# A change to a kernel

A Trainium2 kernel in raw Bass. Each change is traced through the code before it is run; then its result is given, and at the end why.

## The inputs

From the reference program:

~~~python
kernel_name = 'mk_decoder_postln_d2_seqx_r4_f7ab2e'
~~~

The reference program's inputs, by name, type and shape:

~~~text
x: float32 [8, 256, 512]
ctx_2048: float32 [8, 256, 512]
L0_attn_Wq: float32 [512, 512]
L0_attn_Wk: float32 [512, 512]
L0_attn_Wv: float32 [512, 512]
L0_attn_Wo: float32 [512, 512]
L0_xattn_ssm_kernel: float32 [32, 512]
L0_xattn_D: float32 [32]
L0_ffn_weight: float32 [512, 512]
L0_ffn_norm_weight: float32 [512]
L1_attn_Wqkv: float32 [8192, 512]
L1_attn_Wz: float32 [4096, 512]
L1_attn_Wb: float32 [32, 512]
L1_attn_Wa: float32 [32, 512]
L1_attn_conv_w: float32 [8192, 4]
L1_attn_dt_bias: float32 [32]
L1_attn_A_log: float32 [32]
L1_attn_norm_w: float32 [128]
L1_attn_Wout: float32 [512, 4096]
L1_xattn_decay: float32 [1, 16, 1]
L1_ffn_W1: float32 [2048, 512]
L1_ffn_W2: float32 [512, 2048]
~~~

## The kernel

This version passes the check below. Parts that the changes do not touch are left out, as marked.

~~~python
import numpy as np
from contextlib import ExitStack
import concourse.bass as bass
from concourse import mybir
F32 = mybir.dt.float32
F16 = mybir.dt.float16
BF16 = mybir.dt.bfloat16
ALU = mybir.AluOpType
ACT = mybir.ActivationFunctionType
AX = mybir.AxisListType
ENG = mybir.EngineType
P = 128
B, S, D = 8, 256, 512
TOK = B * S
NT = TOK // P
KC = D // P
class Signal:
    def __init__(self, sem, per=0, step=1):
        self.sem, self.per, self.step = sem, per, step
    def at(self, k, unit=0):
        return unit * (self.per * self.step) + k * self.step
# ... lines 22 to 34 left out
    def sb(self, name, shape, dt=F32):
        return self.ctx.enter_context(self.nc.sbuf_tensor(f"{self.stage}_{name}", shape, dt))
# ... lines 37 to 42 left out
class Ahead:
    def __init__(self, nc, stage, ctx, loads):
# ... lines 45 to 47 left out
        with nc.Block() as block:
            @block.sync
            def _(sp):
                for name, _, src in loads:
                    sp.dma_start(self.to[name][:, :, :], src).then_inc(self.loaded[name].sem, 16)
def make_consts(nc, ctx):
    ident = ctx.enter_context(nc.sbuf_tensor("ident", [P, P], F32))
    ident16 = ctx.enter_context(nc.sbuf_tensor("ident16", [P, P], F16))
    ready = Signal(ctx.enter_context(nc.semaphore("ident_ready")))
    with nc.Block() as block:
        @block.gpsimd
        def _(pool):
            nc.gpsimd.memset(ident[:, :], 0.0).then_inc(ready.sem, 1)
            pool.wait_ge(ready.sem, ready.at(1))
            nc.gpsimd.affine_select(out=ident[:, :], in_=ident[:, :], compare_op=ALU.not_equal, fill=1.0,
                                    base=0, pattern=[[-1, P]], channel_multiplier=1).then_inc(ready.sem, 1)
# ... lines 64 to 67 left out
def norm_stage(nc, X, name, guarded=False):
    with ExitStack() as ctx:
        pt = Parts(nc, name, ctx)
        sb = pt.sb
# ... lines 72 to 80 left out
        def _(dve):
# ... lines 82 to 103 left out
            if guarded:
# ... lines 105 to 107 left out
                ve.tensor_scalar(ov[:, :], ov[:, :], float(D), 1.0, ALU.mult, ALU.is_lt).then_inc(gd.sem, 1)
# ... lines 109 to 130 left out
        def _(act):
# ... lines 132 to 135 left out
            nc.scalar.activation(rs[:, :], t[:, :], ACT.Exp, scale=-0.5).then_inc(tab.sem, 1)
            act.wait_ge(shift.sem, shift.at(1))
            for i in range(BY_ACT):
                nc.scalar.activation(X[:, i, :], X[:, i, :], ACT.Identity, bias=nb[:, i:i + 1],
                                     scale=rs[:, i:i + 1]).then_inc(out.sem, 1)
# ... lines 141 to 144 left out
def attn_stage(nc, X, consts, x_dram, xT, WqT, WkT, WvT, WoT):
    with ExitStack() as ctx:
        pt = Parts(nc, "attn", ctx)
        sb, counter = pt.sb, pt.counter
        bank = pt.banks()
# ... lines 150 to 161 left out
        at = sb("at", [P, 2, D])
# ... lines 163 to 169 left out
        load = [counter(f"load{i}", 1, 16) for i in range(2)]
# ... lines 171 to 174 left out
        def _(sp):
            sp.dma_start(xt[:, 0, :, :], xT[:, :, 0:S]).then_inc(load[0].sem, 16)
            for n, src in zip("qkvo", (WqT, WkT, WvT, WoT)):
                sp.dma_start(W[n][:, :, :], src).then_inc(wl.sem, 16)
            sp.dma_start(X[:, :, :], x_dram).then_inc(xl.sem, 16)
            sp.dma_start(xt[:, 1, :, :], xT[:, :, S:2 * S]).then_inc(load[1].sem, 16)
            with nc.Fori(0, B // 2, engines=(ENG.SP,)) as bp:
                for par in range(2):
                    sp.wait_ge(g["proj"].sem, g["proj"].at(10, bp * 2 + par))
                    sp.dma_start(xt[:, par, :, :], xT[:, :, bass.ds((bp * 2 + par + 2) % B * S, S)])\
                        .then_inc(load[par].sem, 16)
            sp.wait_ge(load[0].sem, load[0].at(B // 2 + 1))
            sp.wait_ge(load[1].sem, load[1].at(B // 2 + 1))
# ... lines 188 to 199 left out
        def _(pe):
# ... lines 201 to 229 left out
                    pe.wait_ge(g["add"].sem, g["add"].at(2 - int(before[1]), n))
# ... lines 231 to 242 left out
            pe.wait_ge(load[0].sem, load[0].at(1))
# ... lines 244 to 252 left out
            with nc.Fori(0, B // 2, engines=(ENG.PE,)) as bp:
                for par in range(2):
# ... lines 255 to 275 left out
                        last.then_inc(g["sc"].sem, 1)
# ... lines 277 to 299 left out
                    for j in range(NJ + 2):
# ... lines 301 to 306 left out
                        for name in BEHIND.get(j, ()):
# ... lines 308 to 313 left out
                            else:
                                if i == 0:
                                    pe.wait_ge(load[1 - par].sem, load[1 - par].at(1, bp + par))
# ... lines 317 to 321 left out
        def _(act):
            sc = nc.scalar
            sc.preload_act_table(ACT.Exp)
            def take(i, bk, par, n0, n1):
# ... lines 326 to 328 left out
                if i < 8:
                    sc.activation(K2[:, par, i - 4, :], bk[:, 0:S], ACT.Copy).then_inc(g["kk"].sem, 1)
                else:
                    sc.activation(V2[:, par, i - 8, :], bk[:, :], ACT.Copy).then_inc(g["vv"].sem, 1)
            def acopy(qt, bk, n0, n1):
                act.wait_ge(g["att"].sem, g["att"].at(2 - qt, n1))
                act.wait_ge(g["wo"].sem, g["wo"].at(2 - qt, n0))
                sc.activation(aT[:, qt, :, :].rearrange("p a b -> p (a b)"), bk[:, :], ACT.Copy)\
# ... lines 337 to 341 left out
            with nc.Fori(0, B // 2, engines=(ENG.Activation,)) as bp:
                for par in range(2):
                    n0, n1 = bp * 2 + par, bp * 2 + par + 1
                    for j in range(NJ + 1):
# ... lines 346 to 357 left out
                        for i, h in enumerate(heads) if j < NJ else ():
                            last = sc.activation(pr[:, j % 2, i * nk:(i + 1) * nk], bank[j % 2][:, i * nk:(i + 1) * nk],
                                                 ACT.Exp, bias=nm[:, j, i:i + 1], scale=SC,
# ... lines 361 to 371 left out
        def _(dve):
# ... lines 373 to 394 left out
                ve.tensor_tensor(xx, xx, bk[:, :], ALU.add).then_inc(g["add"].sem, 1)
# ... lines 396 to 402 left out
            with nc.Fori(0, B // 2, engines=(ENG.DVE,)) as bp:
# ... lines 404 to 408 left out
                        dve.wait_ge(g["sc"].sem, g["sc"].at(j + 1, n1))
# ... lines 410 to 439 left out
CH, HR = 32, 8
HW = 12
PAIRS = B * 4 * HR + B * 4
PADK = P - 1 + D
def conv_stage(nc, X, consts, ahead, kpad, dskip, kp_dram):
    with ExitStack() as ctx:
        pt = Parts(nc, "conv", ctx)
        sb, counter = pt.sb, pt.counter
        bank = pt.banks()
# ... lines 449 to 452 left out
        T = sb("T", [P, 2, D])
# ... lines 454 to 457 left out
        ld, kst = counter("load", 0, 16), counter("kstore", 0, 16)
# ... lines 459 to 464 left out
        def rows(src, kc, head, first, *dims):
            v = src[:, kc, :].rearrange("p (b h r) -> p b h r", b=B, h=CH)[:, :, bass.ds(head, 1), first:HW]
            v = v.rearrange("p b h r -> p (b h) r")
            return bass.AP(v.tensor, v.offset, [list(v.ap[0]), list(v.ap[1])] + [list(d) for d in dims])
        def toeplitz(h):
            return bass.AP(kp_dram.tensor, h * PADK, [[1, P], [1, D]])
        @block.sync
        def _(sp):
# ... lines 473 to 479 left out
            with nc.Fori(0, CH // 2 - 1, engines=(ENG.SP,)) as hp:
# ... lines 481 to 486 left out
        def _(pool):
# ... lines 488 to 493 left out
            with nc.Fori(0, CH // 2, engines=(ENG.Pool,)) as hp:
# ... lines 495 to 505 left out
        def _(pe):
# ... lines 507 to 516 left out
            with nc.Fori(0, CH // 2, engines=(ENG.PE,)) as hp:
# ... lines 518 to 537 left out
        def _(act):
            for j in range(KC * 4):
                kc, tg = j // 4, j % 4
                act.wait_ge(xt.sem, xt.at(j + 1))
                dst = xT[:, kc, :].rearrange("p (t r) -> p t r", r=HW)[:, tg * 64:(tg + 1) * 64, :]
                src = bank[j % 4][:, :].rearrange("p (t r) -> p t r", r=HR)
                nc.scalar.activation(dst[:, :, 0:HR], src, ACT.Copy)
                nc.scalar.activation(dst[:, :, HR:HW], src[:, :, 0:HW - HR], ACT.Copy).then_inc(xc.sem, 1)
        @block.vector
        def _(dve):
# ... lines 548 to 553 left out
            with nc.Fori(0, CH // 2, engines=(ENG.DVE,)) as hp:
# ... lines 555 to 587 left out
def ffn0_stage(nc, X, consts, ahead, normw):
    with ExitStack() as ctx:
        pt = Parts(nc, "ffn0", ctx)
        sb, counter = pt.sb, pt.counter
        bank = pt.banks()
        ident = consts["ident"]
        w, wa, wq = ahead.to["W"], sb("wa", [P, KC, D]), sb("wq", [P, KC, D], BF16)
        gam = sb("gam", [P, D])
        xn = sb("xn", [P, NT, D])
        jk = sb("jk", [P, 2, D])
        ss, v, t, r = (sb(n, [P, NT]) for n in ("ss", "v", "t", "r"))
        mx = sb("mx", [P, NT])
        sc = sb("sc", [P, 8])
        xq = sb("xq", [P, 4, D], BF16)
        xqT = sb("xqT", [P, 4, KC, P], BF16)
        ib = sb("ib", [P, P], BF16)
        ld = counter("load", 0, 16)
        names = ("sq", "v", "tab", "nt", "xn", "xg", "mx", "gm", "ga", "sc", "w", "ws", "wsum", "q1", "q2", "tr",
# ... lines 606 to 620 left out
        def _(act):
            s_ = nc.scalar
            s_.preload_act_table(ACT.Ln)
            for i in range(NT):
                if i >= 2:
                    act.wait_ge(g["sq"].sem, g["sq"].at(i - 1))
                s_.activation(jk[:, i % 2, :], X[:, i, :], ACT.Square, accum_out=ss[:, i:i + 1])\
                    .then_inc(g["sq"].sem, 1)
# ... lines 629 to 631 left out
            s_.activation(r[:, :], t[:, :], ACT.Exp, scale=-0.5).then_inc(g["tab"].sem, 1)
            for i in range(NT):
# ... lines 634 to 636 left out
                s_.activation(xqT[:, i % 4, :, :].rearrange("p a b -> p (a b)"),
                              bank[i % 2][:, 0:256].bitcast(BF16), ACT.Copy).then_inc(g["tc"].sem, 1)
        @block.vector
        def _(dve):
# ... lines 641 to 644 left out
            dve.wait_ge(g["sq"].sem, g["sq"].at(NT))
            ve.tensor_scalar(v[:, :], ss[:, :], 1.0 / D, 1e-6, ALU.mult, ALU.add).then_inc(g["v"].sem, 1)
# ... lines 647 to 664 left out
            ve.tensor_scalar(sc[:, 5:6], sc[:, 4:5], 1.0 / (D * D), 1e-5, ALU.mult, ALU.max).then_inc(g["sc"].sem, 1)
            dve.wait_ge(g["sc"].sem, g["sc"].at(1))
            ve.reciprocal(sc[:, 6:7], sc[:, 5:6]).then_inc(g["sc"].sem, 1)
            dve.wait_ge(g["sc"].sem, g["sc"].at(2))
# ... lines 669 to 675 left out
            ve.tensor_scalar(sc[:, 1:2], sc[:, 1:2], 1e-5, None, ALU.max).then_inc(g["sc"].sem, 1)
            dve.wait_ge(g["sc"].sem, g["sc"].at(3))
            ve.reciprocal(sc[:, 2:3], sc[:, 1:2]).then_inc(g["sc"].sem, 1)
            dve.wait_ge(g["sc"].sem, g["sc"].at(4))
            ve.tensor_scalar(sc[:, 2:3], sc[:, 2:3], 127.0, None, ALU.mult).then_inc(g["sc"].sem, 1)
            ve.tensor_scalar(sc[:, 7:8], sc[:, 1:2], sc[:, 5:6], 1.0 / 127.0, ALU.mult, ALU.mult)\
                .then_inc(g["sc"].sem, 1)
            dve.wait_ge(g["sc"].sem, g["sc"].at(6))
# ... lines 684 to 699 left out
                                            ALU.add).then_inc(g["add"].sem, 1)
# ... lines 701 to 718 left out
                        pe.wait_ge(g["add"].sem, g["add"].at(j - 3))
# ... lines 720 to 723 left out
def decay_stage(nc, X, consts, ahead, dec):
    with ExitStack() as ctx:
        pt = Parts(nc, "decay", ctx)
        sb, counter = pt.sb, pt.counter
        bank = pt.banks()
# ... lines 729 to 732 left out
        sq, ms, dc, scn, tr, add = (counter(n) for n in ("sq", "ms", "dc", "scan", "tr", "add"))
# ... lines 734 to 743 left out
        def _(act):
            act.wait_ge(ahead.loaded["C"].sem, ahead.loaded["C"].at(1))
            for kc in range(KC):
                nc.scalar.activation(C[:, kc, :], C[:, kc, :], ACT.Square).then_inc(sq.sem, 1)
        @block.vector
        def _(dve):
# ... lines 750 to 752 left out
            for kc in range(KC):
# ... lines 754 to 757 left out
                dve.wait_ge(sq.sem, sq.at(kc + 1))
# ... lines 759 to 774 left out
def ffn1_stage(nc, X, consts, ahead):
    with ExitStack() as ctx:
        pt = Parts(nc, "ffn1", ctx)
        sb, counter = pt.sb, pt.counter
        bank = pt.banks()
# ... lines 780 to 783 left out
        w1q, w2q = sb("w1q", [P, KC, FF], BF16), sb("w2q", [P, FC, D], BF16)
        sc = sb("sc", [P, 8])
# ... lines 786 to 790 left out
        xf, xq = sb("xf", [P, 2, D]), sb("xq", [P, 2, D], BF16)
# ... lines 792 to 812 left out
        def _(act):
# ... lines 814 to 822 left out
            def scaled(m):
                act.wait_ge(g["mg"].sem, g["mg"].at(1))
                act.wait_ge(g["wsc"].sem, g["wsc"].at(2 * m + 2))
                for q in range(4):
                    s_.activation(quarter[q][m], quarter[q][m], ACT.Identity, bias=magic[:, :],
                                  scale=sc[:, 4 * m + 3:4 * m + 4]).then_inc(g["w1"].sem, 1)
# ... lines 829 to 832 left out
            def up(t):
                for n in range(NB):
# ... lines 835 to 837 left out
                    s_.activation(h[:, t % 2, n * 512:(n + 1) * 512], bank[n][:, :], ACT.Silu,
                                  scale=tok[:, 0, t:t + 1]).then_inc(g["sl"].sem, 1)
            def xcopy(t):
# ... lines 841 to 843 left out
                s_.activation(xqT[:, t % 2, :, :].rearrange("p a b -> p (a b)"),
                              bank[4][:, 0:256].bitcast(BF16), ACT.Copy).then_inc(g["xc"].sem, 1)
            for t in range(NT + 1):
# ... lines 847 to 850 left out
                if j >= 0:
                    for n in range(4):
# ... lines 853 to 855 left out
                        s_.activation(hqT[:, j % 2, 4 * n:4 * n + 4, :].rearrange("p a b -> p (a b)"),
                                      bank[5 + n % 2][:, 0:256].bitcast(BF16), ACT.Copy).then_inc(g["hc"].sem, 1)
        @block.vector
        def _(dve):
            ve = nc.vector
            def weight_scale(m):
# ... lines 862 to 870 left out
                ve.tensor_scalar(sc[:, 4 * m + 2:4 * m + 3], sc[:, 4 * m + 1:4 * m + 2], 1.0 / (D * FF), 1e-5,
# ... lines 872 to 884 left out
            def scales(part, t, src, m, sig):
# ... lines 886 to 933 left out
                                            ALU.add).then_inc(g["add"].sem, 1)
# ... lines 935 to 972 left out
                        pe.wait_ge(g["add"].sem, g["add"].at(1, j - 1))
# ... lines 974 to 979 left out
NKH, NVH, DK = 16, 32, 128
NU = NKH * 4
XS, WS = 16.0, 256.0
# ... lines 983 to 988 stand in the diff
AT = {job: i for i, (job, _) in enumerate(JOBS)}
QKV = {"q": 0, "k": 1, "v0": 2, "v1": 3}
OUT = (3, 4)
ROOM = [8, 7, 7, 6, 7, 8, 7, 8, 9, 6, 7, 6, 6, 99]
def fill_plan():
    todo = [(j, m) for j, (job, _) in enumerate(JOBS) for m in range(PIECES[job[0]])]
# ... lines 995 to 1003 left out
class Turn:
    def __init__(self, base, add):
        self.base, self.add = base, add
    def has(self, off):
# ... lines 1008 to 1024 stand in the diff
def delta_stage(nc, X, consts, WbaT, dtb, alog, Wqkv, Wz, Wout, convw, normw, gt_dram):
    with ExitStack() as ctx:
        pt = Parts(nc, "delta", ctx)
        sb, counter = pt.sb, pt.counter
        bank = pt.banks()
        ident, ident16 = consts["ident"], consts["ident16"]
# ... lines 1031 to 1038 stand in the diff
        st_c, cw = sb("st_c", [P, 16]), sb("cw", [P, 16])
        nw, nws = sb("nw", [P, 1]), sb("nws", [P, 1])
        cj = sb("cj", [P, NT, NVH])
        cju = sb("cju", [P, 4, 2])
        Gb = sb("Gb", [P, 2, 2, 512])
        EL = sb("EL", [P, 4, 384])
        mask_ge = sb("mask_ge", [P, 256])
        lev = sb("lev", [P, LEVELS, 64], F16)
        ones = sb("ones", [P, P])
        eps6 = sb("eps6", [P, 1])
# ... lines 1049 to 1054 stand in the diff
        Lt16 = sb("Lt16", [P, 2, 8, P], F16)
        Xi, XT = sb("Xi", [P, 8, P], F16), sb("XT", [P, 2, 8, P], F16)
        Ll16 = sb("Ll16", [P, 8, P], F16)
# ... lines 1058 to 1061 left out
        so, rr, lr, rn = (sb(n, [P, 8]) for n in ("so", "rr", "lr", "rn"))
        eq = sb("eq", [P, 4, 4])
        og = sb("og", [P, 8, P])
# ... lines 1065 to 1071 stand in the diff
            sv=7, u0=2, r=2, w=2, t16=1, t2=1, o=2,
            so=8, rr=1, lr=1, rn0=1, rn=4, ogs=8, og=2, ct=2, ch=2, cl=2,
        ).items():
            g[name] = counter(name, per)
        g_load = [counter(f"g_load{i}", 1, 16) for i in range(2)]
        w_load = {n: counter(f"load_{n}", 1, 16) for n in ("qkv", "z", "o", "c")}
        CHUNKS = {"qkv": 4, "z": 2, "o": 2}
        w_hi = {n: counter(f"high_{n}", c) for n, c in CHUNKS.items()}
        w_lo = {n: counter(f"low_{n}", c) for n, c in CHUNKS.items()}
# ... lines 1081 to 1093 left out
        ab = F[:, 0, :].rearrange("p (a b) -> p a b", b=NVH)
        rel = F[:, 1, :].rearrange("p (a b) -> p a b", b=NVH)
        ex = F[:, 2, :].rearrange("p (a b) -> p a b", b=NVH)
        lnn = F[:, 3, :].rearrange("p (a b) -> p a b", b=NVH)
# ... lines 1098 to 1113 left out
        def cw_tap(t, k):
            return cw[:, t * 4 + k:t * 4 + k + 1]
        def chunk(name, c, which):
# ... lines 1117 to 1124 stand in the diff
        heads = lambda bk: bk[:, :].rearrange("p (q d) -> p q d", q=4)
        flat = lambda t: t.rearrange("p a b -> p (a b)")
        block = ctx.enter_context(nc.Block())
        @block.sync
        def _(sp):
            sp.dma_start(wba, WbaT).then_inc(pro_d.sem, 16)
            sp.dma_start(dtr, dtb.partition_broadcast(P)).then_inc(pro_d.sem, 16)
            sp.dma_start(al0, alog.partition_broadcast(P)).then_inc(pro_d.sem, 16)
            sp.dma_start(nw[:, :], normw).then_inc(pro_d.sem, 16)
            loads = {"qkv": 0, "c": 0, "z": 0, "o": 0}
# ... lines 1135 to 1147 stand in the diff
                sp.dma_start(gt_dram[:, half * 1024:(half + 1) * 1024], GT).then_inc(pro_g.sem, 16)
            sp.wait_ge(pro_g.sem, pro_g.at(2))
            def load_g(u, kh):
                sp.dma_start(Gb[:, u % 2, :, :], gt_dram[bass.ds(kh % NKH * 2, 2), u * 512:u * 512 + 512]
# ... lines 1152 to 1157 stand in the diff
                    if it.has(4):
                        load_g(it.u(4), it.kh(4))
                if it.u(2) == 0 and it.has(2):
                    kh = it.kh(2)
                    sp.wait_ge(w_lo["qkv"].sem, w_lo["qkv"].at(4, kh))
# ... lines 1163 to 1180 stand in the diff
            gp = nc.gpsimd
            def by_sequencer():
                pool.sem_inc(passed.sem, 1)
# ... lines 1184 to 1188 left out
            gp.affine_select(out=mask_ge[:, 0:128], in_=mask_ge[:, 0:128], compare_op=ALU.is_ge, fill=-1e30,
                             base=0, pattern=[[1, 128]], channel_multiplier=-1).then_inc(pro["c"].sem, 1)
            gp.affine_select(out=tri, in_=ones[:, :], compare_op=ALU.is_ge, fill=0.0, base=0,
                             pattern=[[1, 128]], channel_multiplier=-1).then_inc(pro["c"].sem, 1)
            for lvl in range(LEVELS):
                s = 1 << lvl
                m = lev[:, lvl, :].rearrange("p (n s) -> p n s", s=s)
                gp.affine_select(out=m, in_=m, compare_op=ALU.is_ge, fill=0.0, base=-s,
# ... lines 1197 to 1199 left out
                gp.affine_select(out=m, in_=m, compare_op=ALU.is_ge, fill=0.0, base=2 * s - 1,
# ... lines 1201 to 1203 left out
                gp.affine_select(out=m, in_=m, compare_op=ALU.not_equal, fill=1.0, base=0,
# ... lines 1205 to 1211 left out
            def turn(it):
                def after(name, k, off):
                    if it.has(off):
                        pool.wait_ge(g[name].sem, g[name].at(k, it.n(off)))
                def unit_diagonal(c):
# ... lines 1217 to 1220 left out
                    gp.affine_select(out=diag, in_=diag, compare_op=ALU.not_equal, fill=1.0, base=0,
# ... lines 1222 to 1226 left out
                def gated(b_):
                    after("ogs", 4 * b_ + 4, -1)
                    if b_ == 0:
                        after("zsilu", 2, -1)
# ... lines 1231 to 1244 stand in the diff
                    gp.tensor_copy(right(Xi[:, :, :], 1), right(Pb[:, 0, :, :], 1)).then_inc(g["xir"].sem, 1)
                if it.has(2):
                    u, par = it.u(2), it.u(2) % 2
                    pool.wait_ge(g_load[par].sem, g_load[par].at(it.u(2) // 2 + 1, it.kh(2) * 2))
                    after("la", 6, 1)
                    for b_ in range(2):
                        gsrc = Gb[:, par, :, b_ * 256:(b_ + 1) * 256]
                        dst = EL[:, 2 * b_:2 * b_ + 2, :]
                        gp.tensor_tensor(dst[:, :, 0:256], gsrc[:, :, :], bc(mask_ge[:, :], 1, 2), ALU.add)\
                            .then_inc(g["gm"].sem, 1)
                        gp.tensor_tensor(dst[:, :, 256:384], gsrc[:, :, 128:256], bc(mask_ge[:, 0:128], 1, 2),
                                         ALU.add).then_inc(g["gm"].sem, 1)
                    gp.tensor_copy(cju[:, :, :], cj[:, 4 * u:4 * u + 4, bass.ds(it.kh(2) * 2, 2)])\
                        .then_inc(g["cju"].sem, 1)
                if it.has(1):
                    after("v", 2, 1)
# ... lines 1261 to 1266 stand in the diff
                    by_sequencer()
                    gp.tensor_tensor(Ll16[:, :, :].rearrange("p (q c) i -> p q c i", c=2)[:, :, c, :],
# ... lines 1269 to 1274 left out
                if it.has(2):
                    after("rk", 1, 2)
                    gp.tensor_tensor(F[:, 1, :], F[:, 1, :], rk[:, :], ALU.mult).then_inc(g["khat"].sem, 1)
# ... lines 1278 to 1283 left out
        def _(act):
            sc = nc.scalar
            sc.preload_act_table(ACT.Ln)
            for j in range(KC * 4):
                kc, tg = j // 4, j % 4
                act.wait_ge(pro["t"].sem, pro["t"].at(j + 1))
                sc.activation(xh[:, kc, tg * 512:(tg + 1) * 512], bank[j % 4][:, :], ACT.Copy, scale=XS)\
                    .then_inc(pro["xh"].sem, 1)
            act.wait_ge(pro_d.sem, pro_d.at(4))
            sc.activation(nal, al0, ACT.Exp).then_inc(pro["sp"].sem, 1)
            for n in range(2):
                act.wait_ge(pro["ws"].sem, pro["ws"].at(4 + 3 * n))
                sc.activation(ex, ab, ACT.Exp, scale=-1.0).then_inc(pro["sp"].sem, 1)
                act.wait_ge(pro["sp"].sem, pro["sp"].at(2 + 2 * n))
                sc.activation(lnn, ex, ACT.Ln, bias=1.0).then_inc(pro["sp"].sem, 1)
            def high(name, c, kh):
                act.wait_ge(w_load[name].sem, w_load[name].at(1, kh))
                sc.activation(chunk(name, c, 1), chunk(name, c, 0), ACT.Copy, scale=split_scale(name))\
                    .then_inc(w_hi[name].sem, 1)
            act.wait_ge(pro["cj"].sem, pro["cj"].at(1))
            for q in range(4):
# ... lines 1305 to 1307 left out
                sc.activation(GT[:, (q % 2) * 512:(q % 2 + 1) * 512], bank[2 + q][0:32, :], ACT.Copy)\
# ... lines 1309 to 1312 left out
            for name in ("qkv", "z"):
                for c in range(CHUNKS[name]):
                    high(name, c, 0)
            def turn(it):
                def after(name, k, off):
                    if it.has(off):
                        act.wait_ge(g[name].sem, g[name].at(k, it.n(off)))
# ... lines 1320 to 1341 left out
                def output_norm():
# ... lines 1343 to 1347 left out
                    sc.activation(rn[:, :], lr[:, :], ACT.Exp, scale=-0.5).then_inc(g["rn0"].sem, 1)
                def output_scaled(b_):
# ... lines 1350 to 1353 left out
                    for c in range(2):
                        for q in (2 * b_, 2 * b_ + 1):
                            m = 2 * q + c
                            sc.activation(og[:, m, :], bank[OUT[c]][:, q * P:(q + 1) * P], ACT.Copy,
                                          scale=rn[:, m:m + 1]).then_inc(g["ogs"].sem, 1)
                def output_high(h):
# ... lines 1360 to 1362 left out
                    after("wj", 4, -2)
                    sc.activation(flat(ch[:, 4 * h:4 * h + 4, :]), bank[OUT[h]][:, :], ACT.Copy, scale=XS)\
                        .then_inc(g["ch"].sem, 1)
                def level_x(lvl, off):
# ... lines 1367 to 1369 left out
                    sc.activation(left(Xi[:, :, :], lvl), comp(bank[5], lvl), ACT.Copy).then_inc(g["xc"].sem, 1)
                def first_answer(k):
# ... lines 1372 to 1374 left out
                    sc.activation(flat(W16[:, :, :]), bank[2][:, :], ACT.Copy).then_inc(g["u0"].sem, 1)
                def token_major(b_):
# ... lines 1377 to 1380 left out
                    sc.activation(flat(V[:, it.u(1) % 2, 4 * b_:4 * b_ + 4, :]), bank[(2, 6)[b_]][:, :], ACT.Copy)\
                        .then_inc(g["v"].sem, 1)
                def conv_tap(job):
                    if not it.has(2):
                        return
                    i = QKV[job]
                    after("qj", i + 1, 2)
                    if job == "q":
                        after("s", 3, 1)
                        if it.u(2) == 0:
                            act.wait_ge(w_c.sem, w_c.at(1, it.kh(2)))
                    if job == "v0":
# ... lines 1393 to 1403 stand in the diff
                        after("kss", 1, 1)
                        after("qss", 1, 1)
                        sc.activation(sq[:, i, :], F[:, i, :], ACT.Square).then_inc(g["sq"].sem, 1)
                def gate(t):
                    if not it.has(0):
                        return
                    after("zj", 1 + t, 0)
                    after("og", 2, -1)
                    sc.activation(flat(gz[:, 2 * t:2 * t + 2, :]), bank[AT[f"z{t}"] % 2][:, :], ACT.Silu, scale=CS)\
                        .then_inc(g["zsilu"].sem, 1)
                def key_norm():
# ... lines 1415 to 1420 left out
                    sc.activation(rk[:, :], rk[:, :], ACT.Exp, scale=-0.5).then_inc(g["rk"].sem, 1)
                def next_qkv(c):
                    if it.u(2) == 3 and it.has(2):
                        after("qj", 1 + c, 2)
                        high("qkv", c, it.kh(2) + 1)
                def next_z(c):
                    if it.u(0) == 3 and it.has(0) and it.has(1):
                        after("zj", 2, 0)
                        high("z", c, it.kh(0) + 1)
                def next_o(c):
                    if it.u(-1) == 0 and it.has(-1):
                        after("wj", 4, -2)
                        act.wait_ge(pro["nw"].sem, pro["nw"].at(1))
                        high("o", c, it.kh(-1))
                decays(1, 1)
                output_squares(1, -1)
# ... lines 1437 to 1444 stand in the diff
                conv_tap("k")
                output_scaled(1)
                token_major(0)
                silu_job("q")
                conv_tap("v0")
                token_major(1)
                silu_job("k")
                first_answer(0)
                output_high(0)
# ... lines 1454 to 1459 stand in the diff
                next_qkv(1)
                first_answer(1)
                silu_job("v1")
# ... lines 1463 to 1475 left out
        def _(dve):
# ... lines 1477 to 1494 left out
            for n in range(2):
                if n == 1:
                    dve.wait_ge(pro["g"].sem, pro["g"].at(1))
                for h in range(2):
                    src = ba(1 - n)[h]
                    dst = rel[:, 8 * h:8 * h + 8, :]
                    if n == 0:
                        last = ve.scalar_tensor_tensor(dst, src, CS, bc(dtr, 1, 8), ALU.mult, ALU.add)
                    else:
                        last = ve.tensor_scalar(dst, src, -CS, None, ALU.mult)
# ... lines 1505 to 1508 left out
                dve.wait_ge(pro["sp"].sem, pro["sp"].at(3 + 2 * n))
# ... lines 1510 to 1519 left out
            def low(name, c, kh):
                dve.wait_ge(w_hi[name].sem, w_hi[name].at(c + 1, kh))
                ve.scalar_tensor_tensor(chunk(name, c, 2), chunk(name, c, 0), split_scale(name), chunk(name, c, 1),
                                        ALU.mult, ALU.subtract).then_inc(w_lo[name].sem, 1)
            def conv_weights(kh):
                dve.wait_ge(w_load["c"].sem, w_load["c"].at(1, kh))
                ve.tensor_scalar(cw[:, :], st_c[:, :], CS, None, ALU.mult).then_inc(w_c.sem, 1)
            conv_weights(0)
            for name in ("qkv", "z"):
# ... lines 1529 to 1531 left out
            def turn(it):
                def after(name, k, off):
                    if it.has(off):
                        dve.wait_ge(g[name].sem, g[name].at(k, it.n(off)))
                def conv_lag(job, *lags):
                    if not it.has(2):
                        return
                    i = QKV[job]
                    for lag in lags:
                        if lag == 1:
                            after("tap0", i + 1, 2)
# ... lines 1543 to 1549 stand in the diff
                            .then_inc(g["taps"].sem, 1)
                def level_p(lvl, off):
                    if not it.has(off):
# ... lines 1553 to 1573 left out
                def decayed_j1():
# ... lines 1575 to 1577 left out
                    for a in range(2):
                        src = bank[6][:, :].rearrange("p (b a i) -> p b a i", b=2, a=2)[:, :, a, :]
                        ve.tensor_tensor(
                            LA[:, it.u(1) % 2, :, a, 256:384].rearrange("p (b v) i -> p b v i", b=2),
                            bc(src, 2, 2), EL[:, :, 256:384].rearrange("p (b v) i -> p b v i", b=2), ALU.mult)\
# ... lines 1583 to 1639 left out
                def add_out(t, off):
                    if not it.has(off):
                        return
                    after("wj", 1 + t, off)
                    tile = 4 * it.u(off) + t
                    ve.scalar_tensor_tensor(X[:, tile, :], bank[AT[f"w{t}"] % 2][:, :], CS, X[:, tile, :], ALU.mult,
                                            ALU.add).then_inc(g["wadd"].sem, 1)
                def next_qkv(c):
                    if it.u(2) == 3 and it.has(2):
# ... lines 1649 to 1656 stand in the diff
                        low("z", c, it.kh(0) + 1)
                def next_o(c):
                    if it.u(-1) == 0 and it.has(-1):
                        low("o", c, it.kh(-1))
                level_p(4, 0)
                add_out(2, -2)
                decayed_j0(0)
# ... lines 1664 to 1682 stand in the diff
                output_low(1)
# ... lines 1684 to 1693 stand in the diff
                residual(1)
                level_xt(2, 1)
                next_conv()
# ... lines 1697 to 1707 left out
        def _(pe):
# ... lines 1709 to 1748 left out
            def turn(it):
                def after(name, k, off):
                    if it.has(off):
                        pe.wait_ge(g[name].sem, g[name].at(k, it.n(off)))
                def bank_read(j):
                    p, back = j - 2, 0
                    while back > -6:
                        if p < 0:
                            p, back = p + len(JOBS), back - 1
# ... lines 1758 to 1764 stand in the diff
                                after("wadd", 1 + int(job[1]), off)
                            return
                        p -= 2
                def piece(j, m):
                    job, off = JOBS[j]
                    kind, bk = job[0], bank[j % 2]
# ... lines 1771 to 1773 left out
                    if m == 0:
                        bank_read(j)
                        if job in QKV and u == 0:
                            pe.wait_ge(w_lo["qkv"].sem, w_lo["qkv"].at(QKV[job] + 1, it.kh(off)))
                        if job == "z0" and u == 0:
                            pe.wait_ge(w_lo["z"].sem, w_lo["z"].at(2, it.kh(off)))
                        if job == "w0":
                            after("cl", 2, off)
                            if u == 0:
                                pe.wait_ge(w_lo["o"].sem, w_lo["o"].at(2, it.kh(off)))
                    if kind == "z":
                        sub, r = m // 12, m % 12
                        kc, part = r // 3, r % 3
                        tok = (4 * u + 2 * int(job[1]) + sub) * P
                        xx, ww = ((xh, zh), (xl, zh), (xh, zl))[part]
                        ins = te.matmul(bk[:, sub * 256:(sub + 1) * 256], xx[:, kc, tok:tok + P], ww[:, kc, :],
                                        start=(r == 0), stop=(r == 11))
                        done = "zj"
                    elif kind == "w":
                        tt = int(job[1])
                        v_, part = m // 3, m % 3
                        blk = (tt // 2) * 4 + v_ * 2 + tt % 2
                        cc, ww = ((ch, oh), (cl, oh), (ch, ol))[part]
                        ins = te.matmul(bk[:, :], cc[:, blk, :], ww[:, v_, :], start=(m == 0), stop=(m == 5))
                        done = "wj"
                    else:
# ... lines 1800 to 1802 left out
                        ins = te.matmul(bk[:, :], ww[:, QKV[job], kc, :], xx[:, kc, tok:tok + 512],
                                        start=(m == 0), stop=(m == 11))
                        done = "qj"
# ... lines 1806 to 1851 left out
                def query_sums():
                    if not it.has(2):
                        return
                    after("sq", 1, 2)
                    after("v", 2, 1)
                    for t in range(4):
                        last = te.matmul(bank[6][:, t:t + 1], sq[:, 0, t * P:(t + 1) * P], ones[:, 0:1],
                                         start=True, stop=True)
                    last.then_inc(g["qss"].sem, 1)
                def key_sums():
                    if not it.has(2):
                        return
                    after("sq", 2, 2)
                    after("eq", 1, 2)
                    te.matmul(bank[6][:, :], ones[:, :], sq[:, 1, :], start=True, stop=True)\
                        .then_inc(g["kss"].sem, 1)
                def products_j0(b_):
# ... lines 1869 to 1875 left out
                    kj = F[:, 1, b_ * 256:b_ * 256 + P]
                    te.matmul(bk[:, 0:256], kj, F[:, 1, b_ * 256:(b_ + 1) * 256], start=True, stop=True)
                    te.matmul(bk[:, 256:512], kj, F[:, 0, b_ * 256:(b_ + 1) * 256], start=True, stop=True)\
                        .then_inc(g["s"].sem, 1)
                def products_j1():
# ... lines 1881 to 1883 left out
                    for b_ in range(2):
                        t0 = b_ * 256 + P
                        kj = F[:, 1, t0:t0 + P]
                        te.matmul(bank[6][:, b_ * 256:b_ * 256 + P], kj, kj, start=True, stop=True)
                        last = te.matmul(bank[6][:, b_ * 256 + P:(b_ + 1) * 256], kj, F[:, 0, t0:t0 + P], start=True,
                                         stop=True)
                    last.then_inc(g["s"].sem, 1)
                def values_token_major(b_):
                    if not it.has(1):
                        return
                    if b_ == 0:
                        after("silu", 4, 1)
# ... lines 1896 to 1898 left out
                    for j in range(4):
                        v_, c = j // 2, j % 2
                        last = te.transpose(bank[(2, 6)[b_]][:, j * P:(j + 1) * P],
                                            F[:, 2 + v_, b_ * 256 + c * P:b_ * 256 + (c + 1) * P], ident[:, :])
# ... lines 1903 to 2021 left out
def decoder(nc, a, out):
    filters = nc.dram_tensor("filters", (CH, PADK), F32, kind="Internal").ap()
    g_rows = nc.dram_tensor("g_rows", (NVH, TOK), F32, kind="Internal").ap()
    with ExitStack() as ctx:
        X = ctx.enter_context(nc.sbuf_tensor("X", [P, NT, D], F32))
# ... lines 2027 to 2029 left out
        with ExitStack() as nxt:
            ahead = Ahead(nc, "conv", nxt, [("C", [P, KC, B * CH * HW], a["ctx_rev"])])
            norm_stage(nc, X, "norm0")
            conv_stage(nc, X, consts, ahead, a["filters"], a["dskip"], filters)
        with ExitStack() as nxt:
            ahead = Ahead(nc, "ffn0", nxt, [("W", [P, KC, D], a["W0"])])
# ... lines 2036 to 2038 left out
        delta_stage(nc, X, consts, a["Wba"], a["dt_bias"], a["A_log"], a["Wqkv"], a["Wz"], a["Wout"], a["conv_w"],
# ... lines 2040 to 2044 left out
        with ExitStack() as nxt:
            ff = a["W1"].shape[2]
            ahead = Ahead(nc, "ffn1", nxt, [("W1", [P, KC, ff], a["W1"]), ("W2", [P, ff // P, D], a["W2"])])
# ... lines 2048 to 2051 left out
def layouts(i):
# ... lines 2053 to 2060 left out
    def by_key_head(w):
        n = NKH * DK
        q, k = (w[s:s + n].reshape(NKH, 1, DK, -1) for s in (0, n))
        return _np.concatenate([q, k, w[2 * n:].reshape(NKH, 2, DK, -1)], 1)
    out = {
# ... lines 2066 to 2075 left out
        "Wqkv": by_key_head(i["L1_attn_Wqkv"]).reshape(NKH, 4, DK, KC, P).transpose(0, 4, 1, 3, 2)
        .reshape(NKH, P, 4 * KC * DK),
        "Wz": i["L1_attn_Wz"].reshape(NKH, 2 * DK, KC, P).transpose(0, 3, 2, 1).reshape(NKH, P, 2 * DK * KC),
        "Wout": i["L1_attn_Wout"].reshape(D, NKH, 2, DK).transpose(1, 3, 2, 0).reshape(NKH, DK, 2 * D),
        "conv_w": by_key_head(i["L1_attn_conv_w"]).transpose(0, 2, 1, 3).reshape(NKH, DK, 16),
        "norm_w": i["L1_attn_norm_w"].reshape(DK, 1),
        "decay": _np.repeat(i["L1_xattn_decay"].reshape(-1), D // 16).reshape(KC, P).T,
# ... lines 2083 to 2085 left out
def kernel(**inputs):
# ... lines 2087 to 2093 left out
    out = nc.dram_tensor("out_0", (B, S, D), F32, kind="ExternalOutput").ap()
# ... lines 2095 to 2097 left out
~~~

## The check

Each version is built for the chip and then run in the instruction-level simulator with its race detector on. The run must end, and the outputs must be finite and agree with the reference within bounds. A version can fail by a data race, a semaphore race, a deadlock, NaN or inf, wrong values, a read of memory that it has not written, or a refusal by the build. The simulator fills memory that was never written with NaN and refuses most reads of bytes that still belong to an earlier tile.

## Change 1, to the kernel above

~~~diff
--- before.py
+++ after.py
@@ -983,6 +983,7 @@
 CS = 1.0 / (XS * WS)
 LEVELS = 7
 SLOTS = 14
+LAP = 3
 JOBS = [("w3", -2), ("q", 2), ("k", 2), ("v0", 2), ("z0", 0), ("v1", 2), ("z1", 0),
         ("w0", -1), ("w1", -1), ("w2", -1)]
 PIECES = {"z": 24, "w": 6, "q": 12, "k": 12, "v": 12}
@@ -1008,17 +1009,17 @@
         return self.base is not None or 0 <= self.add + off < NU
     def n(self, off):
         i = self.add + off
-        return i if self.base is None else self.base * 4 + i
+        return i if self.base is None else self.base * (4 * LAP) + i
     def kh(self, off):
         q = (self.add + off) // 4
-        return q if self.base is None else self.base + q
+        return q if self.base is None else self.base * LAP + q
     def u(self, off):
         return (self.add + off) % 4
 def turns(nc, engine, turn):
     for i in range(-2, 2):
         turn(Turn(None, i))
-    with nc.Fori(0, (NU - 4) // 4, engines=(engine,)) as base:
-        for v in range(4):
+    with nc.Fori(0, (NU - 4) // (4 * LAP), engines=(engine,)) as base:
+        for v in range(4 * LAP):
             turn(Turn(base, 2 + v))
     for i in range(NU - 2, NU + 2):
         turn(Turn(None, i))
@@ -1031,8 +1032,7 @@
         xh = sb("xh", [P, KC, TOK], F16)
         xl = sb("xl", [P, KC, TOK], F16)
         st_qkv = sb("st_qkv", [P, 4, KC, P])
-        st_z = sb("st_z", [P, KC, 256])
-        st_o = sb("st_o", [P, 2, D])
+        st_zo = sb("st_zo", [P, KC * 256])
         qkvh, qkvl = sb("qkvh", [P, 4, KC, P], F16), sb("qkvl", [P, 4, KC, P], F16)
         zh, zl = sb("zh", [P, KC, 256], F16), sb("zl", [P, KC, 256], F16)
         oh, ol = sb("oh", [P, 2, D], F16), sb("ol", [P, 2, D], F16)
@@ -1049,6 +1049,7 @@
         F = sb("F", [P, 4, 512])
         sq = sb("sq", [P, 2, 512])
         rk = sb("rk", [P, 512])
+        far = sb("far", [P, 2, 512])
         V = sb("V", [P, 2, 8, P])
         V16 = sb("V16", [P, 4, P], F16)
         LA = sb("LA", [P, 2, 4, 2, 384])
@@ -1065,7 +1066,7 @@
         ch, cl = sb("ch", [P, 8, P], F16), sb("cl", [P, 8, P], F16)
         g = {}
         for name, per in dict(
-            qj=4, zj=2, wj=4, tap0=4, taps=12, silu=4, sq=2, zsilu=2, wadd=4,
+            qj=4, zj=2, wj=4, tap0=4, taps=8, far=4, conv=4, silu=4, sq=2, zsilu=2, wadd=4,
             kss=1, qss=1, lnk=1, rk=1, khat=1, eq=1, gm=4, cju=1, e=8,
             s=3, la=6, dg=2, lt=2, ll=2, vt=2, v=2, v16=1,
             pa=7, px=5, pd=7, pm=7, xc=5, xt=7, xir=1, xti=1,
@@ -1117,8 +1118,12 @@
             if name == "qkv":
                 return (st_qkv, qkvh, qkvl)[which][:, c, :, :].rearrange("p k c -> p (k c)")
             if name == "z":
-                return (st_z, zh, zl)[which][:, 2 * c:2 * c + 2, :].rearrange("p k c -> p (k c)")
-            return (st_o, oh, ol)[which][:, c, :]
+                if which == 0:
+                    return st_zo[:, c * 512:(c + 1) * 512]
+                return (zh, zl)[which - 1][:, 2 * c:2 * c + 2, :].rearrange("p k c -> p (k c)")
+            if which == 0:
+                return st_zo[:, c * 512:(c + 1) * 512]
+            return (oh, ol)[which - 1][:, c, :]
         def split_scale(name):
             return nws[:, 0:1] if name == "o" else WS
         values = [V[:, par, :, :].rearrange("p (q c) d -> p q c d", c=2) for par in range(2)]
@@ -1135,13 +1140,13 @@
             def load(name, kh):
                 dst, src = {
                     "qkv": (st_qkv[:, :, :, :].rearrange("p t k c -> p (t k c)"), Wqkv),
-                    "z": (st_z[:, :, :].rearrange("p k c -> p (k c)"), Wz),
-                    "o": (st_o[:, :, :].rearrange("p a n -> p (a n)"), Wout),
+                    "z": (st_zo[:, :], Wz),
+                    "o": (st_zo[:, :], Wout),
                     "c": (st_c[:, :], convw),
                 }[name]
                 sp.dma_start(dst, src[bass.ds(kh % NKH, 1), :, :].rearrange("a p n -> (a p) n"))\
                     .then_inc(w_load[name].sem, 16)
-            for name in ("qkv", "c", "z", "o"):
+            for name in ("qkv", "c", "z"):
                 load(name, 0)
             for half in range(2):
                 sp.wait_ge(pro["rows"].sem, pro["rows"].at(half + 1))
@@ -1152,6 +1157,8 @@
                              .partition_broadcast(P)).then_inc(g_load[u % 2].sem, 16)
             load_g(0, 0)
             load_g(1, 0)
+            sp.wait_ge(w_lo["z"].sem, w_lo["z"].at(2))
+            load("o", 0)
             def turn(it):
                 if it.has(2):
                     sp.wait_ge(g["gm"].sem, g["gm"].at(4, it.n(2)))
@@ -1163,18 +1170,18 @@
                     load("qkv", kh + 1)
                     sp.wait_ge(w_c.sem, w_c.at(1, kh))
                     load("c", kh + 1)
-                if it.u(0) == 0 and it.has(4):
+                if it.u(0) == 0 and it.has(0) and it.add > 0:
                     sp.wait_ge(w_lo["z"].sem, w_lo["z"].at(2, it.kh(0)))
-                    load("z", it.kh(0) + 1)
+                    load("o", it.kh(0))
                 if it.u(-1) == 1 and it.has(-1) and it.has(3):
                     sp.wait_ge(w_lo["o"].sem, w_lo["o"].at(2, it.kh(-1)))
-                    load("o", it.kh(-1) + 1)
+                    load("z", it.kh(-1) + 1)
             turns(nc, ENG.SP, turn)
             for par in range(2):
                 sp.wait_ge(g_load[par].sem, g_load[par].at(NU // 2 + 1))
             sp.wait_ge(w_load["qkv"].sem, w_load["qkv"].at(NKH + 1))
             sp.wait_ge(w_load["c"].sem, w_load["c"].at(NKH + 1))
-            sp.wait_ge(w_load["z"].sem, w_load["z"].at(NKH + 1))
+            sp.wait_ge(w_load["z"].sem, w_load["z"].at(NKH))
             sp.wait_ge(w_load["o"].sem, w_load["o"].at(NKH))
         @block.gpsimd
         def _(pool):
@@ -1231,14 +1238,27 @@
                     o4 = og[:, 4 * b_:4 * b_ + 4, :].rearrange("p (v c) d -> p v c d", c=2)
                     gp.tensor_tensor(o4, o4, gz[:, 2 * b_:2 * b_ + 2, :].rearrange("p c (v d) -> p v c d", v=2),
                                      ALU.mult).then_inc(g["og"].sem, 1)
+                def conv_far(job):
+                    i = QKV[job]
+                    after("taps", 2 * i + 2, 2)
+                    after("far", i + 1, 2)
+                    dst, src = (t.rearrange("p (b t) -> p b t", b=2) for t in (F[:, i, :], far[:, i % 2, :]))
+                    gp.tensor_tensor(dst[:, :, 3:256], dst[:, :, 3:256], src[:, :, 0:253], ALU.add)\
+                        .then_inc(g["conv"].sem, 1)
                 if it.has(1):
                     unit_diagonal(0)
+                if it.has(2):
+                    conv_far("q")
                 if it.has(-1):
                     gated(0)
                 if it.has(1):
                     unit_diagonal(1)
+                if it.has(2):
+                    conv_far("k")
                 if it.has(-1):
                     gated(1)
+                if it.has(2):
+                    conv_far("v0")
                 if it.has(1):
                     after("pm", 1, 1)
                     by_sequencer()
@@ -1261,6 +1281,8 @@
                     after("sv", 1, 0)
                     by_sequencer()
                     gp.tensor_copy(V16[:, :, :], values[it.u(1) % 2][:, :, 0, :]).then_inc(g["v16"].sem, 1)
+                if it.has(2):
+                    conv_far("v1")
                 def low_L(c):
                     par = it.u(1) % 2
                     after("sv", 6, 0)
@@ -1393,11 +1415,17 @@
                         after("vt", 2, 1)
                     sc.activation(F[:, i, :], bank[AT[job] % 2][:, :], ACT.Copy, scale=cw_tap(i, 3))\
                         .then_inc(g["tap0"].sem, 1)
+                    if i < 2:
+                        after("conv", 3 + i, 1)
+                    else:
+                        after("conv", i - 1, 2)
+                    sc.activation(far[:, i % 2, :], bank[AT[job] % 2][:, :], ACT.Copy, scale=cw_tap(i, 0))\
+                        .then_inc(g["far"].sem, 1)
                 def silu_job(job):
                     if not it.has(2):
                         return
                     i = QKV[job]
-                    after("taps", 3 * (i + 1), 2)
+                    after("conv", i + 1, 2)
                     sc.activation(F[:, i, :], F[:, i, :], ACT.Silu).then_inc(g["silu"].sem, 1)
                     if i < 2:
                         after("silu", i + 1, 2)
@@ -1437,8 +1465,6 @@
                 level_x(4, 0)
                 output_norm()
                 sc.preload_act_table(ACT.Silu)
-                next_o(0)
-                next_o(1)
                 conv_tap("q")
                 level_x(5, 0)
                 output_scaled(0)
@@ -1454,6 +1480,8 @@
                 output_high(1)
                 silu_job("v0")
                 gate(0)
+                next_o(0)
+                next_o(1)
                 conv_tap("v1")
                 level_x(1, 1)
                 next_qkv(0)
@@ -1543,7 +1571,7 @@
                             if job == "q" and it.u(2) == 0:
                                 dve.wait_ge(w_c.sem, w_c.at(1, it.kh(2)))
                         else:
-                            after("taps", 3 * i + lag - 1, 2)
+                            after("taps", 2 * i + lag - 1, 2)
                         dst = F[:, i, :].rearrange("p (b t) -> p b t", b=2)[:, :, lag:256]
                         src = bank[AT[job] % 2][:, :].rearrange("p (b t) -> p b t", b=2)[:, :, 0:256 - lag]
                         ve.scalar_tensor_tensor(dst, src, cw_tap(i, 3 - lag), dst, ALU.mult, ALU.add)\
@@ -1649,8 +1677,8 @@
                         low("qkv", c, it.kh(2) + 1)
                 def next_conv():
                     if it.u(2) == 3 and it.has(2):
-                        after("taps", 12, 2)
-                        after("tap0", 4, 2)
+                        after("taps", 8, 2)
+                        after("far", 4, 2)
                         conv_weights(it.kh(2) + 1)
                 def next_z(c):
                     if it.u(0) == 3 and it.has(0) and it.has(1):
@@ -1664,19 +1692,17 @@
                 output_variance()
                 level_xt(4, 0)
                 add_out(3, -2)
-                next_o(0)
-                next_o(1)
                 level_p(5, 0)
                 decayed_j0(1)
                 newton()
-                conv_lag("q", 1, 2, 3)
+                conv_lag("q", 1, 2)
                 level_xt(5, 0)
                 level_p(6, 0)
                 decayed_j1()
-                conv_lag("k", 1, 2, 3)
+                conv_lag("k", 1, 2)
                 level_xt(6, 0)
                 level_p(0, 1)
-                conv_lag("v0", 1, 2, 3)
+                conv_lag("v0", 1, 2)
                 residual(0)
                 level_xt(0, 1)
                 output_low(0)
@@ -1684,10 +1710,12 @@
                 level_p(1, 1)
                 refined(0)
                 query_norm()
+                next_o(0)
                 conv_lag("v1", 1)
                 second_chunk()
                 level_p(2, 1)
-                conv_lag("v1", 2, 3)
+                conv_lag("v1", 2)
+                next_o(1)
                 level_xt(1, 1)
                 next_qkv(0)
                 next_qkv(1)
@@ -1758,7 +1786,8 @@
                         job, off = JOBS[p][0], JOBS[p][1] + back
                         if it.has(off):
                             if job in QKV:
-                                after("taps", 3 * QKV[job] + 3, off)
+                                after("taps", 2 * QKV[job] + 2, off)
+                                after("far", QKV[job] + 1, off)
                             elif job[0] == "z":
                                 after("zsilu", 1 + int(job[1]), off)
                             else:
~~~

### Trace

1. The hunks in order.
- `LAP = 3`; `n`, `kh` and `turns` go from 4 turns per trip to 12.
- `st_z` and `st_o` become one `st_zo` [P, 1024] F32; `far` [P, 2, 512] F32 is new.
- Counters: `taps` 12 to 8 per unit; `far=4` and `conv=4` are new.
- `chunk` maps which=0 of "z" and "o" onto `st_zo` columns.
- SP: the "o" load follows `w_lo["z"]`, the "z" load follows `w_lo["o"]`; the final z count drops by one.
- Pool: `conv_far` for q, k, v0 and v1, on `F` and `far`.
- ACT: a second read of the projection bank into `far`; `silu_job` waits for `conv`; `next_o` moves after `gate(0)`.
- DVE: lag 3 is dropped; `next_conv` waits for `far`; `next_o` moves around `conv_lag("v1", ...)`.
- PE: `bank_read` waits for `taps` 2i+2 and `far` i+1.

2. Turn arithmetic. NU = 64, so the loop has 60 // 12 = 5 trips with add = 2..13. Base 0, v=0 gives n(0)=2; base 2, add 7 gives n(0)=31 and kh(0)=2*3+1=7=31//4; base 4, add 13 gives 61. The tail begins at 62. `u` stays right because 12 is a multiple of 4. No unit is skipped or repeated.

3. Space. `st_z` was 4*256*4 = 4096 bytes per partition and `st_o` 2*512*4 = 4096. `st_zo` is 4096 and `far` 2*512*4 = 4096. The total is unchanged.

4. Does the staging layout still fit? Chunk c of z was KC rows 2c..2c+1, which is columns c*512..c*512+511 of the flat buffer; chunk c of o is row c, the same columns. The flat DMA `(st_zo[:, :], Wz)` carries 1024 elements. Both agree.

5. Can z and o overwrite each other? z(0) loads first; `sp.wait_ge(w_lo["z"].sem, w_lo["z"].at(2))` precedes o(0). `low` waits for `w_hi`, and `high` waits for the load, so this count covers both readers and the DMA. At turn 1 (u(-1)=0) o(0) is split. At turn 2 (u(-1)=1) SP waits for `w_lo["o"].at(2, 0)` and loads z(1). At turn 3 z(1) is split. At turn 4 SP waits for `w_lo["z"].at(2, 1)`, value 4, and loads o(1). A middle trip, turns 32 to 35, gives o(8), its split, z(9), its split.
   The last: turn 60 loads o(15), turn 61 splits it, and turn 62 fails `has(3)`, since 65 is not below 64. z loads are 1 + 15 = 16 and o loads are 1 + 15 = 16. Both final waits for NKH are met. `it.add > 0` excludes only turn 0 among the turns that qualify.

6. Does the moved `next_o` stop PE? `w0` at turn 4k+1 waits for `w_lo["o"].at(2, k)`, and DVE now does the second chunk after `conv_lag("v1", 2)`. `w0` is job 7 on bank 1; `bank_read` steps back to job 5, v1, and waits for its `taps` 8, so PE waited for v1's taps at that place already. On ACT `next_o` precedes `conv_tap("v1")` and needs only `wj` 4 of off -2, job 0 of the turn, and the load issued one turn before. No cycle shows.

7. Tap counts. q uses `taps` 1 and 2, k 3 and 4, v0 5 and 6, v1 7 and 8. Lag 2 waits for 2i+1, its own lag 1. `conv_far` waits for 2i+2 and `far` i+1. The added range `dst[:, :, 3:256]` from `src[:, :, 0:253]` with tap 0 is what the dropped lag 3 computed, within each batch of 256.

8. Is `far` reused safely? Slot 0 serves q and v0, slot 1 k and v1. q of unit n+2 waits for `conv` 3 of unit n+1, the previous v0; k waits for 4; v0 waits for `conv` 1 of its own unit and v1 for 2. The first unit has no predecessor and `has(1)` drops the wait at turn -2. ACT writes `far` before Pool reads it. Pool's operands are SBUF only, which the Trainium skill's PSUM page demands of that engine.

9. Does Pool block ACT? `silu_job("q")` needs `conv` 1, and Pool reaches it after `unit_diagonal(0)`. `conv_far("v0")` follows `gated(1)`, whose `ogs` 8 comes from `output_scaled(1)`, before `silu_job("q")` on ACT. `conv_far("v1")` follows the `sv` 1 wait. The first waits in `unit_diagonal` are left out, so only the printed lines are cleared.

10. `cw` reuse: `next_conv` waits for `far` 4, ACT's last read of `cw` in the unit, which is after `tap0` 4; `taps` 8 covers DVE. That closes.

11. Is each projection bank read by one engine at a time? Formerly ACT read it once, incremented `tap0`, and DVE's lags followed that wait. Now ACT reads it twice: first into `F`, `.then_inc(g["tap0"].sem, 1)`, then `sc.activation(far[:, i % 2, :], bank[AT[job] % 2][:, :], ACT.Copy, ...)`. DVE's lag 1 still waits only with `after("tap0", i + 1, 2)` and reads `src = bank[AT[job] % 2]...`. No `far` wait stands in `conv_lag`.

12. Run for q of unit 0 at turn -2. AT["q"] = 1, so bank 1. `tap0` reaches 1. DVE may start lag 1 on bank 1, all 128 partitions. ACT skips the `conv` wait (no unit -1) and issues the `far` copy from bank 1, all 128 partitions.
   Does ACT wait for the lags? The only wait between its two reads is `conv`. For q of unit 5 it is `conv` 3 of unit 4, which orders nothing against unit 5's lags. For v0 it is `conv` 1, the q taps of the same unit, not v0's own lags. So no job has an order either way between the `far` read and lag 1.

13. Do two reads matter? The Trainium skill's PSUM page states that ScalarE and VectorE on one bank and quadrant at once raise a collision, a read with a read included, and that colliding readers mostly get wrong data. `bank_read` holds PE back for both readers, so PE's rewrite is safe; the pair ACT and DVE is not. The accesses use the same bank and all four quadrants, so no quadrant split separates them. If DVE is late the reads may miss each other in time, but nothing orders them.

14. Weighing. The staging swap, the turn arithmetic, the `far` slots and the tap counts close. The fault met first is in the first unit: ACT's `far` read and DVE's lag reads of one projection bank share the `tap0` event and have no order after it. The bytes are only read, so a detector that counts only pairs with a write would let it through; the doubt is there. The forecast is an unordered access pair on a PSUM bank.

Verdict before the run: it fails with a data race (chance of passing: 42 in 100).

### Result

The version failed with a data race.

~~~text
PsumBankConflict: PSUM bank conflict (core 0): DVE READ(delta_bank1) and the earlier Activation READ(delta_bank1) both use PSUM bank 1, partitions 0-31, and nothing orders them: the earlier instruction is Activation instruction #453 and engine DVE is only synchronized with Activation instructions through #452.
Prior Instruction I-5409 : ACT Activation out=[dt.float32@delta_far_set:[[1024, 128], [1, 512]]] in=[dt.float32@delta_bank1_set:[[512, 128], [1, 512]], 0, dt.float32@delta_cw_set:[[16, 128], [1, 1]], 0] func=ActivationFunctionType.Copy  update:S[delta_far]++1
Current Instruction I-7936 : DVE TensorScalarPtr wait:S[delta_split_c]>=1 out=[dt.float32@delta_F_set+1:[[2048, 128], [256, 2], [1, 255]]] in=[dt.float32@delta_bank1_set:[[512, 128], [256, 2], [1, 255]], dt.float32@delta_cw_set+2:[[16, 128], [1, 1]], dt.float32@delta_F_set+1:[[2048, 128], [256, 2], [1, 255]]] op0=AluOpType.mult reverse0=False op1=AluOpType.add reverse1=False apply_transpose=False is_tensor_scalar_addr=False is_scalar_tensor_tensor=True is_tensor_tensor_scan=False negate_second_output=False  update:S[delta_taps]++1
~~~

## Trying a fix

Steps 11 to 13 found this. Activation #453 is the `far` copy from `delta_bank1`; DVE is synchronized only through #452, the `tap0` copy. Lag 1 must also wait for `far` i+1.

~~~diff
--- before.py
+++ after.py
@@ -1569,4 +1569,5 @@
                         if lag == 1:
                             after("tap0", i + 1, 2)
+                            after("far", i + 1, 2)
                             if job == "q" and it.u(2) == 0:
                                 dve.wait_ge(w_c.sem, w_c.at(1, it.kh(2)))
~~~

Both ACT reads of a job's bank now end before lag 1, and lag 2 follows lag 1, so all four jobs are ordered. The new risk is a cycle: v0's `far` waits for `conv` 1 and v1's for `conv` 2, which Pool gives behind partly unprinted diagonal waits. The q and k lags precede both on DVE, so a cycle looks unlikely. No count or space changes; a second hidden fault remains possible. Chance of passing: 77 in 100.

The patched version passed the check.

The run confirms that the new `far` wait orders the reads and closes no cycle in the simulator; the patched version was not run on a chip. The patch cures the fault. It gives up the overlap of lag 1 with the `far` copy, and lag 1 now also inherits that copy's `conv` wait. The kept `tap0` wait is covered by `far`.

## Why change 1 failed

The rule that decides the case is on the Trainium skill's PSUM page: two engines on one bank and quadrant collide, reads against reads included. Before the change ACT read each projection bank once, so the `tap0` wait put DVE behind ACT's last read of it. On a chip, overlapping reads raise `PSUM_COLLISION` and mostly return wrong data; that run was not made.

The trace in hindsight. The forecast was right, by the right cause; steps 11 and 12 decided it. Step 11 leaves out the `w_c` wait that q's lag 1 also has when `it.u(2) == 0`; DVE raises it itself, so it orders nothing against ACT. The doubt in step 14, that a detector "that counts only pairs with a write would let it through", is settled: the message reports a read against a read. Step 5 calls turns 32 to 35 "A middle trip", but with `LAP = 3` they are four of the twelve turns, 26 to 37, of one trip; the loads it lists are right. Step 6 says that ACT's `next_o` "needs only" two things, but it also waits for `pro["nw"]`, and the load of o(0) is issued before the turns, not one turn before; neither slip touches the verdict. Step 9 leaned on left-out waits in `unit_diagonal` and said so. The patched version, which adds only the `far` wait, shows that the staging swap, turn arithmetic and tap counts of steps 2 to 10 pass the check together. ACT's `far` copy waits for none of its own job's lags, which fits the run's ending without a deadlock.

To carry over. When a change adds a second read of a PSUM bank on one engine, check that every access by another engine to the same bank and quadrant is ordered against that read too, before it or after it. A wait for the first read's increment does not cover the second, and two reads collide too.
